# A change to a kernel

A Trainium2 kernel in raw Bass. Each change is traced through the code before it is run; then its result is given, and at the end why.

## The inputs

From the reference program:

~~~python
kernel_name = 'mk_perceiver_d1_seqx_r2_53ed5f'
~~~

The reference program's inputs, by name, type and shape:

~~~text
x: float32 [8, 64, 512]
ctx_1024: float32 [8, 1601, 512]
L0_xattn_Wq: float32 [512, 512]
L0_xattn_bq: float32 [512]
L0_xattn_Wk: float32 [512, 512]
L0_xattn_bk: float32 [512]
L0_xattn_Wv: float32 [512, 512]
L0_xattn_bv: float32 [512]
L0_xattn_Wo: float32 [512, 512]
L0_xattn_bo: float32 [512]
L0_attn_Wl: float32 [512, 512]
L0_attn_Wr: float32 [512, 512]
L0_attn_att_l: float32 [1, 64]
L0_attn_att_r: float32 [1, 64]
L0_attn_Wf: float32 [512, 512]
L0_attn_ln_gamma: float32 [512]
L0_attn_ln_beta: float32 [512]
L0_ffn_router_w: float32 [8, 512]
L0_ffn_router_b: float32 [8]
L0_ffn_w1: float32 [8, 4096, 512]
L0_ffn_b1: float32 [8, 4096]
L0_ffn_w2: float32 [8, 512, 2048]
L0_ffn_b2: float32 [8, 512]
~~~

## The kernel

This version passes the check below. Parts that the changes do not touch are left out, as marked.

~~~python
import concourse.bass as bass
from concourse import mybir
from contextlib import ExitStack
F32 = mybir.dt.float32
I32 = mybir.dt.int32
U32 = mybir.dt.uint32
ALU = mybir.AluOpType
ACT = mybir.ActivationFunctionType
AX = mybir.AxisListType
P = 128
B, S, D = 8, 64, 512
KEYS = 1601
TOK = B * S
T = TOK // P
KD = D // P
JF = KEYS // P
REST = KEYS - JF * P
J = JF + 1
H, HD = 8, 64
E, FF = 8, 2048
M2 = FF // P
W = 64
CH_MAX = 2 * TOK // W + E
PAIRS = B // 2
NC = (KEYS + 511) // 512
NCOLS = [min(512, KEYS - n * 512) for n in range(NC)]
PIECES = 4
SCALE = 1.0 / float(D / 16) ** 0.5
EPS = 1e-5
LOWEST = -3.0e38
class Order:
    def __init__(self, eng, sem, base=0):
        self.eng, self.sem, self.base, self.n = eng, sem, base, 0
    def step(self, ins):
        self.n += 1
        ins.then_inc(self.sem, 1)
        return self.n
    def settle(self, n=None):
        self.eng.wait_ge(self.sem, self.base + (self.n if n is None else n))
    def link(self, ins):
        self.step(ins)
        self.settle()
def perceiver_layer(nc, x, ctx_in, ctxT_in_, wq, bq, wk, bk, wv, bv, wo, bo, wl, wr, att_l, att_r, wf, gamma, beta,
                    rw, rb, w1, b1, w2, b2, out):
    es = ExitStack()
    def sem(name):
        return es.enter_context(nc.semaphore(name))
# ... lines 48 to 54 stand in the diff
        base_i = es.enter_context(nc.sbuf_tensor("base_i", [P, E + 1], I32))
        dest_i = es.enter_context(nc.sbuf_tensor("dest_i", [P, 2, T], I32))
        rows_in = nc.dram_tensor("rows_in", [(CH_MAX + 2) * W, D], F32, kind="Internal").ap()
        rows_out = nc.dram_tensor("rows_out", [(CH_MAX + 2) * W, D], F32, kind="Internal").ap()
        def area(start, *shape):
# ... lines 60 to 66 stand in the diff
            names = "abcd"[:len(shape)]
            return v.rearrange(f"p ({' '.join(names)}) -> p {' '.join(names)}",
                               **dict(zip(names[1:], shape[1:])))
        W1A, W2A, W1B = 0, NW1, NW1 + NW2
        w1buf = [area(W1A, PIECES, 2, KD, 512), area(W1B, PIECES, 2, KD, 512)]
        w2buf = area(W2A, M2, D)
        NT = 2 * KD * KEYS
# ... lines 74 to 141 stand in the diff
        cnt, chs, basef = take(E), take(E), take(E + 1)
        cmp7, cmp9 = take(E, 7), take(E + 1, E)
        endC = at
        at = shared
        b1_s = [take(PIECES, 512) for _ in range(2)]
        cols = take(D)
        b2_s = [cols[0:W, :], take(D)[0:W, :]]
        yrow = cols[W:P, :]
        xg = take(D)[0:W, :]
        xgT = take(KD, W)
        glu = [xn[:, 2, :], take(512)]
# ... lines 153 to 189 stand in the diff
        zero_ok, filled = sem("zero_ok"), sem("filled")
        scattered = sem("scattered")
        w1_in = [[sem(f"w1_in{i}_{n}") for n in range(PIECES)] for i in range(2)]
        w2_in = [sem(f"w2_in{n}") for n in range(2)]
        bias_in = [sem(f"bias_in{i}") for i in range(2)]
# ... lines 195 to 200 left out
        passed = {e.engine: sem(f"passed_{n}") for n, e in (("pe", nc.tensor), ("pool", nc.gpsimd), ("dve", nc.vector))}
        block = es.enter_context(nc.Block())
        def hold(eng, sem_, value):
            eng.wait_ge(sem_, value)
            eng.sem_inc(passed[eng.engine], 1)
        def chunk_range(eng, e):
            lo = eng.value_load(base_i[0:1, bass.ds(e, 1)], min_val=0, max_val=CH_MAX - 1)
            hi = eng.value_load(base_i[0:1, bass.ds(e + 1, 1)], min_val=1, max_val=CH_MAX)
            return lo, hi
# ... lines 210 to 216 stand in the diff
                o_ = n * 2 * KD * 512
                w_ = 2 * KD * NCOLS[n]
                sp.dma_start(ctxT[n].rearrange("p a k c -> p (a k c)"),
                             ctxT_in_[bass.ds(i, 1), :, o_:o_ + w_].rearrange("o p c -> (o p) c")).then_inc(ctxT_in[n], 16)
            def load_rows(i):
                for a_ in range(2):
                    rows = ctx_in[bass.ds(i * 2 + a_, 1), :, :].rearrange("o k d -> (o k) d")
                    sp.dma_start(ctx[a_][:, 0:JF, :],
                                 rows[0:JF * P, :].rearrange("(p j) d -> p j d", j=JF)).then_inc(ctx_in_s, 16)
# ... lines 226 to 234 stand in the diff
                    sp.wait_ge(sc_done, i * NC + (n + 1 - NC))
                    load_turned(i, n)
                sp.wait_ge(av_done, i)
                load_rows(i)
            def load_biases(e, r):
                for a_ in range(2):
                    sp.dma_start(b1_s[r][a_ * W:(a_ + 1) * W, :, :].rearrange("p q c -> p (q c)"),
                                 b1[bass.ds(e, 1), a_, :].rearrange("o c -> (o c)").partition_broadcast(W)).then_inc(bias_in[r], 16)
                sp.dma_start(b2_s[r], b2[bass.ds(e, 1), :].rearrange("o c -> (o c)").partition_broadcast(W)).then_inc(bias_in[r], 16)
# ... lines 244 to 248 left out
            def load_down(e):
                for n in range(2):
                    sp.dma_start(w2buf[:, n * (M2 // 2):(n + 1) * (M2 // 2), :].rearrange("p m d -> p (m d)"),
                                 w2[bass.ds(e, 1), :, n * (NW2 // 2):(n + 1) * (NW2 // 2)].rearrange("o p c -> (o p) c"))\
                      .then_inc(w2_in[n], 16)
            sp.wait_ge(av_done, PAIRS)
# ... lines 255 to 266 stand in the diff
                    _, hi = chunk_range(sp, ep * 2 + r)
                    sp.wait_ge(down_done, hi)
                    load_down(ep * 2 + (r + 1))
                    sp.wait_ge(yrow_ok, hi)
                    load_biases(ep * 2 + (r + 2), r)
                    load_weights(ep * 2 + (r + 2), r)
            _, hi = chunk_range(sp, E - 2)
            sp.wait_ge(down_done, hi)
# ... lines 275 to 280 left out
        def _(pool):
# ... lines 282 to 301 left out
            o.link(g.affine_select(out=place, in_=place, compare_op=ALU.not_equal, fill=1.0, base=-S,
                                   pattern=[[-1, S]], channel_multiplier=1))
            for i in range(2):
# ... lines 305 to 344 stand in the diff
            for k in range(2):
                for t in range(T):
                    pool.indirect_dma_start(
                        out=rows_in, out_offset=bass.IndirectOffsetOnAxis(ap=dest_i[:, k, t:t + 1].bitcast(U32), axis=0),
                        in_=xn[:, t, :], in_offset=None).then_inc(scattered, 16)
            pool.wait_ge(gate_ok, 1)
            pool.wait_ge(scattered, 16 * 2 * T)
# ... lines 352 to 363 left out
            for t in range(T):
                for k in range(2):
                    pool.indirect_dma_start(
                        out=got[:, k, t, :], out_offset=None, in_=rows_out,
                        in_offset=bass.IndirectOffsetOnAxis(ap=dest_i[:, k, t:t + 1].bitcast(U32), axis=0)).then_inc(got_in[t], 16)
        @block.scalar
        def _(act):
            a = nc.scalar
            for dst, src in ((bq_s, bq), (bk_s, bk), (bv_s, bv)):
                act.dma_start(dst, src).then_inc(small_in, 16)
            act.dma_start(rw_s, rw).then_inc(small_in, 16)
            act.dma_start(bo_s, bo.partition_broadcast(P)).then_inc(wide_in, 16)
# ... lines 376 to 381 stand in the diff
                             ACT.Copy).then_inc(xnT_ok, 1)
            act.wait_ge(small_in, 16 * 7)
            for m in range(KD):
                act.wait_ge(q_done, m + 1)
                a.activation(qT[:, m, :], bank[(0, 1, 6, 7)[m]][:, :], ACT.Identity,
                             bias=bq_s[:, m:m + 1]).then_inc(qT_ok, 1)
            for m in range(KD):
                act.wait_ge(qk_done, m + 1)
# ... lines 390 to 433 stand in the diff
                for u in range(2):
                    act.wait_ge(lin_ok, c * 2 + (u + 1))
                    a.activation(glu[u], glu[u], ACT.Silu).then_inc(silu_ok, 1)
                    act.wait_ge(hidt_done, c * 2 + (u + 1))
                    a.activation(hidT[:, u, :, :], bank[5 + u][:, :].rearrange("p (c n) -> p c n", c=4),
                                 ACT.Copy).then_inc(hidT_ok, 1)
        @block.tensor
        def _(pe):
            mm = nc.tensor.matmul
            def tr(dst, src, n=P):
                return nc.tensor.transpose(dst, src, ident[0:n, 0:n])
            def blocks(dst, lhs, rhs):
                for k in range(KD):
                    ins = mm(dst, lhs(k), rhs(k), start=(k == 0), stop=(k == KD - 1))
                return ins
            pe.wait_ge(const_ok, 1)
            for t in range(T):
                pe.wait_ge(xn_ok, t + 1)
                for k in range(KD):
                    ins = tr(bank[2 + t][:, k * P:(k + 1) * P], xn[:, t, k * P:(k + 1) * P])
# ... lines 454 to 462 left out
                    .then_inc(qk_done, 1)
            for t in range(T):
                ins = blocks(bank[0][:, t:t + 1], lambda k: qT[:, k, t * P:(t + 1) * P], lambda k: bk_s[:, k:k + 1])
# ... lines 466 to 558 stand in the diff
                mm(bank[5][:, t * E:(t + 1) * E], below, both[:, t, :], start=True, stop=(t == 0))
                for u in range(t):
                    mm(bank[5][:, t * E:(t + 1) * E], ones, both[:, u, :], start=False, stop=(u == t - 1))
            for t in range(T):
                ins = mm(bank[5][:, T * E:(T + 1) * E], ones, both[:, t, :], start=(t == 0), stop=(t == T - 1))
            ins.then_inc(rank_done, 1)
            def turn_rows(n):
                hold(pe, xg_in, n)
                for k in range(KD):
                    ins = tr(bank[7][:, k * W:(k + 1) * W], xg[:, k * P:(k + 1) * P], W)
                ins.then_inc(xgt_done, 1)
            def up(r, q):
                for k in range(KD):
                    for a_ in range(2):
                        ins = mm(bank[q][a_ * W:(a_ + 1) * W, :], xgT[:, k, :], w1buf[r][:, q, a_, k, :],
# ... lines 574 to 607 left out
                            down(1, n)
        @block.vector
# ... lines 610 to 711 stand in the diff
            o.link(v.tensor_tensor(lg, bank[4][:, 0:T * E].rearrange("p (t e) -> p t e", t=T), wideT(rb_s), ALU.add))
            def pick(src, best, hot):
# ... lines 714 to 775 left out
def kernel(**inputs):
# ... lines 777 to 785 left out
    b1 = a["L0_ffn_b1"].reshape(E, 2, 2, 2, 512)
# ... lines 787 to 810 left out
    ins, args = {}, []
    for name, arr in arrays.items():
        arr = np.ascontiguousarray(arr)
        ins[f"in_{name}"] = arr
        args.append(nc.dram_tensor(f"in_{name}", arr.shape, mybir.dt.from_np(arr.dtype), kind="ExternalInput").ap())
    args.append(nc.dram_tensor("out", (TOK, D), F32, kind="ExternalOutput").ap())
# ... lines 817 to 819 left out
~~~

## The check

Each version is built for the chip and then run in the instruction-level simulator with its race detector on. The run must end, and the outputs must be finite and agree with the reference within bounds. A version can fail by a data race, a semaphore race, a deadlock, NaN or inf, wrong values, a read of memory that it has not written, or a refusal by the build. The simulator fills memory that was never written with NaN and refuses most reads of bytes that still belong to an earlier tile.

## Change 1, to the kernel above

~~~diff
--- before.py
+++ after.py
@@ -48,7 +48,7 @@
     with es:
         NW1 = M2 * 2 * KD * P
         NW2 = M2 * D
-        NARENA = 53100
+        NARENA = 53184
         arena = es.enter_context(nc.sbuf_tensor("arena", [P, NARENA], F32))
         psum = es.enter_context(nc.psum_tensor("psum", [P, 8 * 512], F32))
         bank = [psum[:, i * 512:(i + 1) * 512] for i in range(8)]
@@ -60,7 +60,7 @@
             n = 1
             for s in shape:
                 n *= s
-            assert start + n <= NARENA
+            assert start + n <= NARENA, start + n
             v = arena[:, start:start + n]
             if len(shape) == 1:
                 return v
@@ -74,68 +74,54 @@
         NCTX = J * D
         ctxT = [area(n * 2 * KD * 512, 2, KD, NCOLS[n]) for n in range(NC)]
         ctx = [area(NT + i * NCTX, J, D) for i in range(2)]
-        at = NT
-        wq_s = area(at, KD, D)
-        wk_s = area(at + KD * D, KD, D)
-        xnT = area(at + 2 * KD * D, KD, TOK)
-        qT = area(at + 3 * KD * D, KD, TOK)
-        NB = KD * D
-        att_tmp = area(W1B, 4, 512)
-        assert NT + 2 * NCTX <= W1B + 2048
-        at = W1B + 2048
-        wv_s, wo_s, wl_s, wr_s, wf_s = (area(at + i * NB, KD, D) for i in range(5))
-        aT = area(at + 5 * NB, KD, TOK)
-        qkT = area(at + 6 * NB, KD, TOK)
-        vT = qkT
-        hT = aT
-        fr = wv_s.rearrange("p k d -> p (k d)").rearrange("p (t d) -> p t d", t=T)
-        hsT = vT
-        xT = hT
-        assert 7 * NB + 2048 <= NW1
-        at = W1B + NW1
+        at = NT + 2 * NCTX
         def take(*shape):
             nonlocal at
-            v = area(at, *shape)
             n = 1
-            for s in shape:
-                n *= s
+            for d_ in shape:
+                n *= d_
             at += n
-            return v
+            return area(at - n, *shape)
+        wv_s, wo_s, wl_s, wr_s, wf_s = (take(KD, D) for _ in range(5))
+        wq_s, wk_s, xnT, qT = wl_s, wr_s, wf_s, wo_s
+        qkT = take(KD, TOK)
+        x2T = qkT
+        pr = take(KEYS)
+        bo_s = pr[:, 0:D]
+        ao = take(D)
+        place = take(S)
+        same = take(P)
+        zeros = take(P)
+        assert at <= W1B + NW1, at
+        at = W1B + NW1
         xres = take(T, D)
         xn = take(T, D)
-        h_nat = xn
         ident = take(P)
-        ones = take(P)
-        same = take(P)
-        below = take(P)
-        place = take(S)
-        bq_s, bk_s, bv_s = take(KD), take(KD), take(KD)
-        iota = take(E)
-        over = take(7)
-        tri = take(E + 1, E)
-        rb_s = take(E)
-        rw_s = take(KD, E)
-        attl_s, attr_s = take(HD), take(HD)
-        stats, mv, rstd = take(T, 6), take(T, 2), take(T)
-        half = take(1)
         gate = take(2, T)
         shared = at
-        pr = take(KEYS)
-        prT = take(J, P)
+        gamma_s, beta_s = take(D), take(D)
         qp = take(KD, P)
-        ao = take(D)
+        v_nat, vT, h_nat, hT, fr, att_p = take(D), take(KD, P), take(D), take(KD, P), take(D), take(D)
+        wide = [take(D) for _ in range(2)]
+        yn, hsT = fr, vT
+        aT = hT
+        ones = take(P)
+        below = take(P)
+        bq_s, bk_s, bv_s = take(KD), take(KD), take(KD)
+        iota, over, tri = take(E), take(7), take(E + 1, E)
+        rb_s, rw_s = take(E), take(KD, E)
+        attl_s, attr_s = take(HD), take(HD)
+        stats, mv, rstd, half = take(T, 6), take(T, 2), take(T), take(1)
         bkq = take(T)
         bkq1, mx, mxr, nb, den, rec = (take(1) for _ in range(6))
-        bo_s = take(D)
-        zeros = take(D)
+        sl, sr, slm, srx = take(H), take(H), take(H), take(2)
+        lg = take(T, E)
+        over_prT = at
+        prT = take(J, P)
         endB = at
-        at = shared
-        lk = [take(D) for _ in range(2)]
-        spread = [take(2, H, S) for _ in range(1)][0]
-        gamma_s, beta_s = take(D), take(D)
-        sl, sr, slm, srx = take(T, H), take(T, H), take(T, H), take(2)
-        mxl = take(P)
-        lg, eq, cand, oh1, oh2, lg2, both, rank = (take(T, E) for _ in range(8))
+        at = over_prT
+        mxl = wide[0][:, 0:P]
+        eq, cand, oh1, oh2, lg2, both, rank = (take(T, E) for _ in range(7))
         top = take(2, T)
         idx, ew, wsum = take(T), take(T), take(T)
         dst_f = take(2, T)
@@ -153,37 +139,36 @@
         hid = [xn[:, 3, :], take(512)]
         hidT = xn[:, 0:2, :].rearrange("p u (c n) -> p u c n", c=4)
         endD = at
-        print("SBUF floats", endB, endC, endD)
         assert max(endB, endC, endD) <= NARENA, (endB, endC, endD)
         got = area(W1A, 2, T, D)
-        x_in = sem("x_in")
+        x_in = [sem(f"x_in{t}") for t in range(T)]
         wqk_in = sem("wqk_in")
         small_in = sem("small_in")
-        wide_in = sem("wide_in")
+        wide_in, gb_in = sem("bo_in"), sem("gamma_beta_in")
         ctxT_in = [sem(f"ctxT_in{n}") for n in range(NC)]
         ctx_in_s = sem("ctx_in")
         wc_in = sem("wc_in")
         const_ok = sem("const_ok")
         p_order, v_order, a_order = sem("p_order"), sem("v_order"), sem("a_order")
-        rstd_ok = sem("rstd_ok")
-        var_ok = sem("var_ok")
-        xn_ok = sem("xn_ok")
-        xb_ok = sem("xb_ok")
+        var_ok = [sem(f"var{n}_ok") for n in range(4)]
+        rstd_ok = [sem(f"rstd{n}_ok") for n in range(4)]
+        xn_ok, xb_ok = sem("xn_ok"), sem("xb_ok")
         xt_done, xnT_ok = sem("xt_done"), sem("xnT_ok")
         q_done, qT_ok = sem("q_done"), sem("qT_ok")
         qk_done, qkT_ok = sem("qk_done"), sem("qkT_ok")
         bkq_done, bkq_ok = sem("bkq_done"), sem("bkq_ok")
         qp_ok, sc_done, row_order, nb_ok, exp_ok = sem("qp_ok"), sem("sc_done"), sem("row_order"), sem("nb_ok"), sem("exp_ok")
-        prt_done, prt_act, prt_dve = sem("prt_done"), sem("prt_act"), sem("prt_dve")
+        prt_done, prT_ok = sem("prt_done"), sem("prT_ok")
         av_done, rec_ok, ao_ok, at_done, aT_ok = sem("av_done"), sem("rec_ok"), sem("ao_ok"), sem("at_done"), sem("aT_ok")
-        v_done, vT_ok = sem("v_done"), sem("vT_ok")
+        v_done, v_ok, vt_done, vT_ok = sem("v_done"), sem("v_ok"), sem("vt_done"), sem("vT_ok")
         o_done, x1_ok = sem("o_done"), sem("x1_ok")
         h_ok, ht_done, hT_ok = sem("h_ok"), sem("ht_done"), sem("hT_ok")
-        f_done, fr_ok = sem("f_done"), sem("fr_ok")
-        srs_ok, srT_done, mxl_ok, srm_done = sem("srs_ok"), sem("srT_done"), sem("mxl_ok"), sem("srm_done")
+        fl_done, fr_done, fr_ok = sem("fl_done"), sem("fr_done"), sem("fr_ok")
+        side_order, sr_ok, srT_done, mxl_ok, srm_done = sem("side_order"), sem("sr_ok"), sem("srT_done"), sem("mxl_ok"), sem("srm_done")
         spread_ok, st_done, arg_ok, pexp_ok = sem("spread_ok"), sem("st_done"), sem("arg_ok"), sem("pexp_ok")
         pden_done, pn_ok, hs_done, hsT_ok = sem("pden_done"), sem("pn_ok"), sem("hs_done"), sem("hsT_ok")
-        wf_done, yn_ok, x2_ok = sem("wf_done"), sem("yn_ok"), sem("x2_ok")
+        wf_done, yn_ok, g_order, x2_ok = sem("wf_done"), sem("yn_ok"), sem("g_order"), sem("x2_ok")
+        n_order, y_free = sem("n_order"), sem("y_free")
         xn2_ok, x2t_done, xT_ok = sem("xn2_ok"), sem("x2t_done"), sem("xT_ok")
         lg_done, top_ok, ew_ok, hot_ok, rank_done = sem("lg_done"), sem("top_ok"), sem("ew_ok"), sem("hot_ok"), sem("rank_done")
         base_ok, dest_ok, gate_ok = sem("base_ok"), sem("dest_ok"), sem("gate_ok")
@@ -210,7 +195,7 @@
         @block.sync
         def _(sp):
             for t in range(T):
-                sp.dma_start(xres[:, t, :], x[t * P:(t + 1) * P, :]).then_inc(x_in, 16)
+                sp.dma_start(xres[:, t, :], x[t * P:(t + 1) * P, :]).then_inc(x_in[t], 16)
             sp.dma_start(wq_s, wq).then_inc(wqk_in, 16)
             sp.dma_start(wk_s, wk).then_inc(wqk_in, 16)
             def load_turned(i, n):
@@ -226,9 +211,10 @@
                     sp.dma_start(ctx[a_][0:REST, JF, :], rows[JF * P:KEYS, :]).then_inc(ctx_in_s, 16)
             for n in range(NC):
                 load_turned(0, n)
+            load_rows(0)
+            sp.dma_start(wv_s, wv).then_inc(wc_in, 16)
             sp.wait_ge(bkq_done, 1)
-            load_rows(0)
-            for src, dst in ((wv, wv_s), (wo, wo_s), (wl, wl_s), (wr, wr_s), (wf, wf_s)):
+            for src, dst in ((wo, wo_s), (wl, wl_s), (wr, wr_s), (wf, wf_s)):
                 sp.dma_start(dst, src).then_inc(wc_in, 16)
             with sp.Fori(1, PAIRS) as i:
                 for n in range(NC):
@@ -255,12 +241,8 @@
             load_weights(0, 0)
             load_down(0)
             sp.wait_ge(lg_done, T)
-            sp.wait_ge(pn_ok, T)
+            sp.wait_ge(filled, 32 * ((CH_MAX + 2) * W // P))
             load_weights(1, 1)
-            sp.wait_ge(gate_ok, 1)
-            sp.wait_ge(scattered, 16 * 2 * T)
-            load_biases(0, 0)
-            load_biases(1, 1)
             sp.wait_ge(base_ok, 1)
             with sp.Fori(0, E // 2 - 1) as ep:
                 for r in range(2):
@@ -305,40 +287,47 @@
                 o.link(g.memset(same[i * S:(i + 1) * S, i * S:(i + 1) * S], 1.0))
             for e in range(1, E + 1):
                 o.link(g.memset(tri[:, e, 0:e], 1.0))
-            o.settle()
             g.memset(zeros, 0.0).then_inc(const_ok, 1)
-            pool.wait_ge(const_ok, 1)
-            for n in range((CH_MAX + 2) * W // P):
-                pool.dma_start(rows_in[n * P:(n + 1) * P, :], zeros).then_inc(filled, 16)
-                pool.dma_start(rows_out[n * P:(n + 1) * P, :], zeros).then_inc(filled, 16)
-            def layer_rstd(n):
-                pool.wait_ge(var_ok, n + 1)
-                g.tensor_tensor(rstd[:, n % T:n % T + 1], mv[:, n % T, 1:2], half, ALU.pow).then_inc(rstd_ok, 1)
+            def layer_rstd(kind, n, col):
+                pool.wait_ge(var_ok[kind], n + 1)
+                g.tensor_tensor(rstd[:, col:col + 1], mv[:, col, 1:2], half, ALU.pow).then_inc(rstd_ok[kind], 1)
             for n in range(T):
-                layer_rstd(n)
+                layer_rstd(0, n, n)
             pool.wait_ge(wide_in, 16)
             for t in range(T):
                 pool.wait_ge(xn_ok, t + 1)
                 g.tensor_tensor(xres[:, t, :], xres[:, t, :], bo_s, ALU.add).then_inc(xb_ok, 1)
             def queries(i):
                 g.tensor_copy(qp, qkT[:, :, bass.ds(i * P, P)]).then_inc(qp_ok, 1)
+            def tile_rows(ap, t):
+                return ap[:, bass.ds(t, 1), :].rearrange("p o d -> p (o d)")
+            def tile_c(t, more):
+                layer_rstd(1, t, 1)
+                if more:
+                    pool.wait_ge(sc_done, t * NC + 2 * NC)
+                    queries(t + 2)
+                layer_rstd(2, t, 2)
+                og = Order(pool, g_order, t * 2)
+                pool.wait_ge(yn_ok, t + 1)
+                og.link(g.tensor_tensor(yn, yn, gamma_s, ALU.mult))
+                og.link(g.tensor_tensor(yn, yn, beta_s, ALU.add))
+                rows = tile_rows(xres, t)
+                g.tensor_tensor(rows, rows, yn, ALU.add).then_inc(x2_ok, 1)
+                layer_rstd(3, t, 3)
             pool.wait_ge(qkT_ok, KD)
             queries(0)
-            with pool.Fori(1, PAIRS) as i:
-                pool.wait_ge(sc_done, i * NC)
-                queries(i)
-            for n in range(T, 3 * T):
-                layer_rstd(n)
-            for t in range(T):
-                pool.wait_ge(yn_ok, t + 1)
-                if t == 0:
-                    pool.wait_ge(wide_in, 48)
-                buf = xn[:, t, :]
-                o.link(g.tensor_tensor(buf, buf, gamma_s, ALU.mult))
-                o.link(g.tensor_tensor(buf, buf, beta_s, ALU.add))
-                g.tensor_tensor(xres[:, t, :], xres[:, t, :], buf, ALU.add).then_inc(x2_ok, 1)
-            for n in range(3 * T, 4 * T):
-                layer_rstd(n)
+            pool.wait_ge(sc_done, NC)
+            queries(1)
+            pool.wait_ge(gb_in, 32)
+            with pool.Fori(0, PAIRS - 2) as t:
+                tile_c(t, True)
+            tile_c(PAIRS - 2, False)
+            pool.wait_ge(const_ok, 1)
+            wide_zeros = zeros.unsqueeze(1).to_broadcast([P, KD, P])
+            for n in range((CH_MAX + 2) * W // P):
+                for table in (rows_in, rows_out):
+                    pool.dma_start(table[n * P:(n + 1) * P, :].rearrange("p (k c) -> p k c", k=KD), wide_zeros).then_inc(filled, 16)
+            tile_c(PAIRS - 1, False)
             pool.wait_ge(filled, 32 * ((CH_MAX + 2) * W // P))
             pool.wait_ge(dest_ok, 1)
             pool.wait_ge(xn2_ok, T)
@@ -376,6 +365,8 @@
             act.dma_start(rb_s, rb.partition_broadcast(P)).then_inc(small_in, 16)
             act.dma_start(attl_s, att_l.partition_broadcast(P)).then_inc(small_in, 16)
             act.dma_start(attr_s, att_r.partition_broadcast(P)).then_inc(small_in, 16)
+            act.dma_start(gamma_s, gamma.partition_broadcast(P)).then_inc(gb_in, 16)
+            act.dma_start(beta_s, beta.partition_broadcast(P)).then_inc(gb_in, 16)
             for t in range(T):
                 act.wait_ge(xt_done, t + 1)
                 a.activation(xnT[:, :, t * P:(t + 1) * P], bank[2 + t][:, :].rearrange("p (k c) -> p k c", k=KD),
@@ -390,44 +381,62 @@
                 a.activation(qkT[:, m, :], bank[2 + m][:, :], ACT.Copy).then_inc(qkT_ok, 1)
             act.wait_ge(bkq_done, 1)
             a.activation(bkq, bank[0][:, 0:T], ACT.Copy).then_inc(bkq_ok, 1)
-            with act.Fori(0, PAIRS) as i:
+            def wide_exp(i):
                 act.wait_ge(nb_ok, i + 1)
                 a.activation(pr, psum[:, 0:KEYS], ACT.Exp, bias=nb, scale=SCALE, accum_out=den).then_inc(exp_ok, 1)
-                for n in (0, 2):
+            def turned_exps(i):
+                for n in range(NC):
                     act.wait_ge(prt_done, i * NC + (n + 1))
-                    a.activation(prT[:, 4 * n:4 * n + 4, :], bank[4][:, :].rearrange("p (j c) -> p j c", j=4),
-                                 ACT.Copy).then_inc(prt_act, 1)
-                act.wait_ge(at_done, i + 1)
-                a.activation(aT[:, :, bass.ds(i * P, P)], bank[7][:, :].rearrange("p (k c) -> p k c", k=KD),
-                             ACT.Copy).then_inc(aT_ok, 1)
-            act.wait_ge(aT_ok, PAIRS)
-            act.dma_start(gamma_s, gamma.partition_broadcast(P)).then_inc(wide_in, 16)
-            act.dma_start(beta_s, beta.partition_broadcast(P)).then_inc(wide_in, 16)
-            for m in range(KD):
-                act.wait_ge(v_done, m + 1)
-                a.activation(vT[:, m, :], bank[m][:, :], ACT.Identity, bias=bv_s[:, m:m + 1]).then_inc(vT_ok, 1)
-            for t in range(T):
-                act.wait_ge(ht_done, t + 1)
-                a.activation(hT[:, :, t * P:(t + 1) * P], bank[t][:, :].rearrange("p (k c) -> p k c", k=KD),
-                             ACT.Copy).then_inc(hT_ok, 1)
-            for t in range(T):
-                act.wait_ge(f_done, 2 * t + 2)
-                a.activation(fr[:, t, :], bank[t][:, :], ACT.Copy).then_inc(fr_ok, 1)
-            for t in range(T):
+                    if n < NC - 1:
+                        ins = a.activation(prT[:, 4 * n:4 * n + 4, :], bank[n].rearrange("p (j c) -> p j c", j=4), ACT.Copy)
+                    else:
+                        ins = a.activation(prT[0:REST, JF, :], bank[n][0:REST, 0:P], ACT.Copy)
+                    ins.then_inc(prT_ok, 1)
+            def turned(dst, src, done, n, ok):
+                act.wait_ge(done, n)
+                a.activation(dst, src.rearrange("p (k c) -> p k c", k=KD), ACT.Copy).then_inc(ok, 1)
+            def values(t):
+                act.wait_ge(v_done, t + 1)
+                a.activation(v_nat, bank[5], ACT.Copy).then_inc(v_ok, 1)
+                act.wait_ge(vt_done, t + 1)
+                for k in range(KD):
+                    ins = a.activation(vT[:, k, :], bank[6][:, k * P:(k + 1) * P], ACT.Identity, bias=bv_s[:, k:k + 1])
+                ins.then_inc(vT_ok, 1)
+                turned(hT, bank[5], ht_done, t + 1, hT_ok)
+            def right_side(t):
+                act.wait_ge(fr_done, t + 1)
+                a.activation(fr, bank[7], ACT.Copy).then_inc(fr_ok, 1)
+            def heads(t):
                 act.wait_ge(arg_ok, t + 1)
-                a.activation(att_tmp[:, t, :], att_tmp[:, t, :], ACT.Exp).then_inc(pexp_ok, 1)
-            for t in range(T):
-                for b2_ in range(2):
-                    act.wait_ge(hs_done, 2 * t + b2_ + 1)
-                    a.activation(hsT[:, :, t * P + b2_ * S:t * P + (b2_ + 1) * S],
-                                 bank[4 + 2 * (t % 2) + b2_][:, 0:KD * S].rearrange("p (k c) -> p k c", k=KD),
-                                 ACT.Copy).then_inc(hsT_ok, 1)
-            for t in range(T):
-                act.wait_ge(x2t_done, t + 1)
-                a.activation(xT[:, :, t * P:(t + 1) * P], bank[t][:, :].rearrange("p (k c) -> p k c", k=KD),
-                             ACT.Copy).then_inc(xT_ok, 1)
+                a.activation(att_p, att_p, ACT.Exp).then_inc(pexp_ok, 1)
+                act.wait_ge(hs_done, t + 1)
+                for b_ in range(2):
+                    ins = a.activation(hsT[:, :, b_ * S:(b_ + 1) * S], bank[6 + b_][:, 0:KD * S].rearrange("p (k c) -> p k c", k=KD), ACT.Copy)
+                ins.then_inc(hsT_ok, 1)
+            wide_exp(0)
+            turned_exps(0)
+            turned(aT, bank[7], at_done, 1, aT_ok)
+            with act.Fori(1, PAIRS) as i:
+                values(i - 1)
+                wide_exp(i)
+                right_side(i - 1)
+                turned_exps(i)
+                heads(i - 1)
+                turned(aT, bank[7], at_done, i + 1, aT_ok)
+            values(PAIRS - 1)
+            right_side(PAIRS - 1)
+            heads(PAIRS - 1)
+            for t in range(T):
+                turned(x2T[:, :, t * P:(t + 1) * P], bank[(0, 1, 2, 3)[t]], x2t_done, t + 1, xT_ok)
             act.wait_ge(top_ok, 1)
             a.activation(ew, ew, ACT.Exp).then_inc(ew_ok, 1)
+            act.wait_ge(gate_ok, 1)
+            act.wait_ge(scattered, 16 * 2 * T)
+            for e in range(2):
+                for a_ in range(2):
+                    act.dma_start(b1_s[e][a_ * W:(a_ + 1) * W, :, :].rearrange("p q c -> p (q c)"),
+                                  b1[e, a_, :].partition_broadcast(W)).then_inc(bias_in[e], 16)
+                act.dma_start(b2_s[e], b2[e, :].partition_broadcast(W)).then_inc(bias_in[e], 16)
             act.wait_ge(base_ok, 1)
             total = act.value_load(base_i[0:1, E:E + 1], min_val=1, max_val=CH_MAX)
             with act.Fori(0, total) as c:
@@ -466,93 +475,110 @@
             ins.then_inc(bkq_done, 1)
             pe.wait_ge(qkT_ok, KD)
             pe.wait_ge(bkq_ok, 1)
-            with pe.Fori(0, PAIRS) as i:
-                hold(pe, qp_ok, i + 1)
-                for n in range(NC):
-                    hold(pe, ctxT_in[n], i * 16 + 16)
-                    for k in range(KD):
-                        for a_ in range(2):
-                            ins = mm(psum[a_ * S:(a_ + 1) * S, n * 512:n * 512 + NCOLS[n]], qp[:, k, a_ * S:(a_ + 1) * S],
-                                     ctxT[n][:, a_, k, :], start=(k == 0), stop=(k == KD - 1))
-                    ins.then_inc(sc_done, 1)
+            def scores(i, n):
+                hold(pe, ctxT_in[n], i * 16 + 16)
+                for k in range(KD):
+                    for a_ in range(2):
+                        ins = mm(psum[a_ * S:(a_ + 1) * S, n * 512:n * 512 + NCOLS[n]], qp[:, k, a_ * S:(a_ + 1) * S],
+                                 ctxT[n][:, a_, k, :], start=(k == 0), stop=(k == KD - 1))
+                ins.then_inc(sc_done, 1)
+            def turn_exps(i):
                 hold(pe, exp_ok, i + 1)
                 for n in range(NC):
-                    if n >= 2:
-                        hold(pe, (prt_act, prt_dve)[n % 2], i * 2 + 1)
                     for j in range(4 * n, min(4 * n + 4, J)):
                         w_ = REST if j == JF else P
-                        ins = tr(bank[4 + n % 2][0:w_, (j % 4) * P:(j % 4 + 1) * P], pr[:, j * P:j * P + w_])
+                        ins = tr(bank[n][0:w_, (j % 4) * P:(j % 4 + 1) * P], pr[:, j * P:j * P + w_])
                     ins.then_inc(prt_done, 1)
-                hold(pe, ctx_in_s, i * 64 + 64)
-                for j in range(J):
+            def weigh(i, js):
+                for j in js:
+                    if j == 0:
+                        hold(pe, ctx_in_s, i * 64 + 64)
                     if j % 4 == 0:
-                        n = j // 4
-                        hold(pe, (prt_act, prt_dve)[n % 2], i * 2 + (n // 2 + 1))
+                        hold(pe, prT_ok, i * NC + (j // 4 + 1))
                     w_ = REST if j == JF else P
                     for a_ in range(2):
-                        ins = mm(bank[6][a_ * S:(a_ + 1) * S, :], prT[0:w_, j, a_ * S:(a_ + 1) * S], ctx[a_][0:w_, j, :],
+                        ins = mm(bank[4][a_ * S:(a_ + 1) * S, :], prT[0:w_, j, a_ * S:(a_ + 1) * S], ctx[a_][0:w_, j, :],
                                  start=(j == 0), stop=(j == J - 1))
-                ins.then_inc(av_done, 1)
-                hold(pe, ao_ok, i + 1)
+                    if j == J - 1:
+                        ins.then_inc(av_done, 1)
+            def turn(dst, src, ok, n, done):
+                hold(pe, ok, n)
                 for k in range(KD):
-                    ins = tr(bank[7][:, k * P:(k + 1) * P], ao[:, k * P:(k + 1) * P])
-                ins.then_inc(at_done, 1)
-            pe.wait_ge(aT_ok, PAIRS)
+                    ins = tr(dst[:, k * P:(k + 1) * P], src[:, k * P:(k + 1) * P])
+                ins.then_inc(done, 1)
+            def project(dst, lhsT, w_, ok, n, done):
+                hold(pe, ok, n)
+                blocks(dst, lambda k: lhsT[:, k, :], lambda k: w_[:, k, :]).then_inc(done, 1)
+            def step_bc(i, b, c):
+                t = i - 1
+                if b:
+                    hold(pe, qp_ok, i + 1)
+                    scores(i, 0)
+                if c:
+                    hold(pe, y_free, t + 1)
+                    project(bank[5], aT, wv_s, aT_ok, t + 1, v_done)
+                if b:
+                    scores(i, 1)
+                if c:
+                    turn(bank[6], v_nat, v_ok, t + 1, vt_done)
+                if b:
+                    scores(i, 2)
+                if c:
+                    project(bank[7], vT, wo_s, vT_ok, t + 1, o_done)
+                if b:
+                    scores(i, 3)
+                if c:
+                    turn(bank[5], h_nat, h_ok, t + 1, ht_done)
+                    project(bank[6], hT, wl_s, hT_ok, t + 1, fl_done)
+                    blocks(bank[7], lambda k: hT[:, k, :], lambda k: wr_s[:, k, :]).then_inc(fr_done, 1)
+                if b:
+                    turn_exps(i)
+                if c:
+                    hold(pe, sr_ok, t + 1)
+                    tr(bank[5][0:H, 0:P], sr).then_inc(srT_done, 1)
+                if b:
+                    weigh(i, range(0, 2))
+                if c:
+                    hold(pe, mxl_ok, t + 1)
+                    mm(bank[5][:, 256:256 + H], mxl[0:H, :], ident[0:H, 0:H], start=True, stop=True).then_inc(srm_done, 1)
+                if b:
+                    weigh(i, range(2, 5))
+                if c:
+                    hold(pe, spread_ok, t + 1)
+                    for n in range(2):
+                        ins = mm(bank[6 + n], same, wide[n], start=True, stop=True)
+                    ins.then_inc(st_done, 1)
+                if b:
+                    weigh(i, range(5, 8))
+                if c:
+                    hold(pe, pexp_ok, t + 1)
+                    mm(bank[5], same, att_p, start=True, stop=True).then_inc(pden_done, 1)
+                if b:
+                    weigh(i, range(8, 10))
+                if c:
+                    hold(pe, pn_ok, t + 1)
+                    for h in range(H):
+                        for b_ in range(2):
+                            q = (h % 2) * HD
+                            ins = mm(bank[6 + b_][q:q + HD, (h // 2) * S:(h // 2 + 1) * S],
+                                     fr[b_ * S:(b_ + 1) * S, h * HD:(h + 1) * HD],
+                                     att_p[b_ * S:(b_ + 1) * S, h * S:(h + 1) * S], start=True, stop=True)
+                    ins.then_inc(hs_done, 1)
+                if b:
+                    weigh(i, range(10, J))
+                if c:
+                    project(bank[5], hsT, wf_s, hsT_ok, t + 1, wf_done)
+                if b:
+                    turn(bank[7], ao, ao_ok, i + 1, at_done)
+            step_bc(0, True, False)
             pe.wait_ge(wc_in, 16 * 5)
-            for m in range(KD):
-                blocks(bank[m][:, :], lambda k: wv_s[:, k, m * P:(m + 1) * P], lambda k: aT[:, k, :]).then_inc(v_done, 1)
-            pe.wait_ge(vT_ok, KD)
-            for t in range(T):
-                blocks(bank[4 + t][:, :], lambda k: vT[:, k, t * P:(t + 1) * P], lambda k: wo_s[:, k, :]).then_inc(o_done, 1)
-            for t in range(T):
-                pe.wait_ge(h_ok, t + 1)
-                for k in range(KD):
-                    ins = tr(bank[t][:, k * P:(k + 1) * P], h_nat[:, t, k * P:(k + 1) * P])
-                ins.then_inc(ht_done, 1)
-            for t in range(T):
-                pe.wait_ge(hT_ok, t + 1)
-                blocks(bank[4 + t][:, :], lambda k: hT[:, k, t * P:(t + 1) * P], lambda k: wl_s[:, k, :]).then_inc(f_done, 1)
-                blocks(bank[t][:, :], lambda k: hT[:, k, t * P:(t + 1) * P], lambda k: wr_s[:, k, :]).then_inc(f_done, 1)
-            for t in range(T):
-                pe.wait_ge(srs_ok, t + 1)
-                tr(bank[4 + t][0:H, 0:P], sr[:, t, :]).then_inc(srT_done, 1)
-                pe.wait_ge(mxl_ok, t + 1)
-                mm(bank[4 + t][:, 256:256 + H], mxl[0:H, :], ident[0:H, 0:H], start=True, stop=True).then_inc(srm_done, 1)
-            def self_scores(t):
-                pe.wait_ge(spread_ok, t + 1)
-                if t == 0:
-                    pe.wait_ge(fr_ok, T)
-                mm(bank[0][:, :], same, spread[:, 0, :, :].rearrange("p h n -> p (h n)"), start=True, stop=True)
-                mm(bank[1][:, :], same, spread[:, 1, :, :].rearrange("p h n -> p (h n)"), start=True, stop=True).then_inc(st_done, 1)
-            def self_weigh(t):
-                pe.wait_ge(pexp_ok, t + 1)
-                mm(bank[2 + t % 2][:, :], same, att_tmp[:, t, :], start=True, stop=True).then_inc(pden_done, 1)
-                pe.wait_ge(pn_ok, t + 1)
-                if t >= 2:
-                    pe.wait_ge(hsT_ok, 2 * (t - 1))
-                for b_ in range(2):
-                    for h in range(H):
-                        q = (h % 2) * HD
-                        ins = mm(bank[4 + 2 * (t % 2) + b_][q:q + HD, (h // 2) * S:(h // 2 + 1) * S],
-                                 fr[b_ * S:(b_ + 1) * S, t, h * HD:(h + 1) * HD],
-                                 att_tmp[b_ * S:(b_ + 1) * S, t, h * S:(h + 1) * S], start=True, stop=True)
-                    ins.then_inc(hs_done, 1)
-            self_scores(0)
-            for t in range(T):
-                if t + 1 < T:
-                    self_scores(t + 1)
-                self_weigh(t)
-            for t in range(T):
-                pe.wait_ge(hsT_ok, 2 * t + 2)
-                blocks(bank[t][:, :], lambda k: hsT[:, k, t * P:(t + 1) * P], lambda k: wf_s[:, k, :]).then_inc(wf_done, 1)
-            for t in range(T):
-                pe.wait_ge(xn2_ok, t + 1)
-                for k in range(KD):
-                    ins = tr(bank[t][:, k * P:(k + 1) * P], xn[:, t, k * P:(k + 1) * P])
-                ins.then_inc(x2t_done, 1)
-            for t in range(T):
+            with pe.Fori(1, PAIRS) as i:
+                step_bc(i, True, True)
+            step_bc(PAIRS, False, True)
+            for t in range(T):
+                turn(bank[t], xn[:, t, :], xn2_ok, t + 1, x2t_done)
                 pe.wait_ge(xT_ok, t + 1)
-                blocks(bank[4][:, t * E:(t + 1) * E], lambda k: xT[:, k, t * P:(t + 1) * P], lambda k: rw_s[:, k, :])\
+                blocks(bank[4][:, t * E:(t + 1) * E], lambda k: x2T[:, k, t * P:(t + 1) * P], lambda k: rw_s[:, k, :])\
                     .then_inc(lg_done, 1)
             pe.wait_ge(hot_ok, 1)
             for t in range(T):
@@ -610,102 +636,123 @@
         def _(dve):
             v = nc.vector
             o = Order(dve, v_order)
-            def norm_stats(n, src):
-                t = n % T
-                o.link(v.bn_stats(stats[:, t, :], src))
-                o.link(v.bn_aggr(mv[:, t, :], stats[:, t, :]))
-                v.tensor_scalar(mv[:, t, 1:2], mv[:, t, 1:2], EPS, None, ALU.add).then_inc(var_ok, 1)
-            def normalise(n, dst, src):
-                t = n % T
-                dve.wait_ge(rstd_ok, n + 1)
-                return v.tensor_scalar(dst, src, mv[:, t, 0:1], rstd[:, t:t + 1], ALU.subtract, ALU.mult)
-            for t in range(T):
-                if t == 0:
-                    dve.wait_ge(x_in, 16 * T)
-                norm_stats(t, xres[:, t, :])
-            for t in range(T):
-                normalise(t, xn[:, t, :], xres[:, t, :]).then_inc(xn_ok, 1)
-            dve.wait_ge(bkq_ok, 1)
-            with dve.Fori(0, PAIRS) as i:
+            def norm_stats(kind, col, src, oc):
+                dve.sem_inc(passed[dve.engine], 1)
+                oc.link(v.bn_stats(stats[:, col, :], src))
+                dve.sem_inc(passed[dve.engine], 1)
+                oc.link(v.bn_aggr(mv[:, col, :], stats[:, col, :]))
+                v.tensor_scalar(mv[:, col, 1:2], mv[:, col, 1:2], EPS, None, ALU.add).then_inc(var_ok[kind], 1)
+            def normalise(kind, n, col, dst, src):
+                dve.wait_ge(rstd_ok[kind], n + 1)
+                return v.tensor_scalar(dst, src, mv[:, col, 0:1], rstd[:, col:col + 1], ALU.subtract, ALU.mult)
+            for t in range(T):
+                dve.wait_ge(x_in[t], 16)
+                norm_stats(0, t, xres[:, t, :], o)
+                if t:
+                    normalise(0, t - 1, t - 1, xn[:, t - 1, :], xres[:, t - 1, :]).then_inc(xn_ok, 1)
+            normalise(0, T - 1, T - 1, xn[:, T - 1, :], xres[:, T - 1, :]).then_inc(xn_ok, 1)
+            def tile_rows(ap, t):
+                return ap[:, bass.ds(t, 1), :].rearrange("p o d -> p (o d)")
+            def row_max(i):
                 ob = Order(dve, row_order, i * 3)
                 ob.link(v.tensor_copy(bkq1, bkq[:, bass.ds(i, 1)]))
-                dve.wait_ge(sc_done, i * NC + NC)
+                hold(dve, sc_done, i * NC + NC)
                 ob.link(v.tensor_reduce(mx, psum[:, 0:KEYS], AX.X, ALU.max))
                 ob.link(v.tensor_tensor(mxr, mx, bkq1, ALU.add))
                 v.tensor_scalar(nb, bkq1, mxr, SCALE, ALU.subtract, ALU.mult).then_inc(nb_ok, 1)
+            def row_recip(i):
                 dve.wait_ge(exp_ok, i + 1)
                 v.reciprocal(rec, den).then_inc(rec_ok, 1)
-                for n in (1, 3):
-                    dve.wait_ge(prt_done, i * NC + (n + 1))
-                    if n == 1:
-                        v.tensor_copy(prT[:, 4:8, :], bank[5][:, :].rearrange("p (j c) -> p j c", j=4)).then_inc(prt_dve, 1)
-                    else:
-                        v.tensor_copy(prT[0:REST, JF, :], bank[5][0:REST, 0:P]).then_inc(prt_dve, 1)
-                dve.wait_ge(av_done, i + 1)
-                dve.wait_ge(rec_ok, i + 1)
-                v.tensor_scalar(ao, bank[6][:, :], rec, None, ALU.mult).then_inc(ao_ok, 1)
-            for t in range(T):
-                dve.wait_ge(o_done, t + 1)
-                dve.wait_ge(xb_ok, t + 1)
-                o.link(v.tensor_tensor(xres[:, t, :], bank[4 + t][:, :], xres[:, t, :], ALU.add))
-                norm_stats(T + t, xres[:, t, :])
-                normalise(T + t, xn[:, t, :], xres[:, t, :]).then_inc(h_ok, 1)
-            for t in range(T):
-                for side, (att, dst) in enumerate(((attl_s, sl), (attr_s, sr))):
-                    tmp = lk[side]
-                    if side:
-                        dve.wait_ge(fr_ok, t + 1)
-                        o.link(v.scalar_tensor_tensor(out=tmp, in0=fr[:, t, :], scalar=0.01, in1=fr[:, t, :],
-                                                      op0=ALU.mult, op1=ALU.max))
-                    else:
-                        dve.wait_ge(f_done, 2 * t + 1)
-                        o.link(v.tensor_scalar(tmp, bank[4 + t][:, :], 0.01, None, ALU.mult))
-                        o.link(v.tensor_tensor(tmp, bank[4 + t][:, :], tmp, ALU.max))
-                    th = tmp.rearrange("p (h d) -> p h d", h=H)
-                    o.link(v.tensor_tensor(th, th, att.unsqueeze(1).to_broadcast([P, H, HD]), ALU.mult))
-                    ins = v.tensor_reduce(dst[:, t, :], th, AX.X, ALU.add)
-                    if side:
-                        ins.then_inc(srs_ok, 1)
-                    else:
-                        o.step(ins)
-            o.settle()
-            for t in range(T):
+            def attended(i):
+                hold(dve, av_done, i + 1)
+                hold(dve, rec_ok, i + 1)
+                v.tensor_scalar(ao, bank[4], rec, None, ALU.mult).then_inc(ao_ok, 1)
+            def add_cross(t):
+                on = Order(dve, n_order, t * 9)
+                hold(dve, o_done, t + 1)
+                rows = tile_rows(xres, t)
+                on.link(v.tensor_tensor(rows, bank[7], rows, ALU.add))
+                norm_stats(1, 1, rows, on)
+                normalise(1, t, 1, h_nat, rows).then_inc(h_ok, 1)
+            def side(t, n):
+                os_ = Order(dve, side_order, t * 10 + 4 * n)
+                tmp = wide[n]
+                if n:
+                    dve.wait_ge(fr_ok, t + 1)
+                    os_.link(v.scalar_tensor_tensor(out=tmp, in0=fr, scalar=0.01, in1=fr, op0=ALU.mult, op1=ALU.max))
+                else:
+                    dve.wait_ge(fl_done, t + 1)
+                    os_.link(v.tensor_scalar(tmp, bank[6], 0.01, None, ALU.mult))
+                    os_.link(v.tensor_tensor(tmp, bank[6], tmp, ALU.max))
+                th = tmp.rearrange("p (h d) -> p h d", h=H)
+                att = (attl_s, attr_s)[n]
+                os_.link(v.tensor_tensor(th, th, att.unsqueeze(1).to_broadcast([P, H, HD]), ALU.mult))
+                ins = v.tensor_reduce((sl, sr)[n], th, AX.X, ALU.add)
+                if n:
+                    ins.then_inc(sr_ok, 1)
+                else:
+                    os_.link(ins)
+            def spread_left(t):
+                os_ = Order(dve, side_order, t * 10 + 6)
                 dve.wait_ge(srT_done, t + 1)
-                o.link(v.tensor_reduce(srx[0:H, :], bank[4 + t][0:H, 0:P].rearrange("h (b m) -> h b m", b=2), AX.X, ALU.max))
+                os_.link(v.tensor_reduce(srx[0:H, :], bank[5][0:H, 0:P].rearrange("h (b m) -> h b m", b=2), AX.X, ALU.max))
                 v.tensor_copy(mxl[0:H, :].rearrange("h (b m) -> h b m", b=2),
                               srx[0:H, :].unsqueeze(2).to_broadcast([H, 2, S])).then_inc(mxl_ok, 1)
                 dve.wait_ge(srm_done, t + 1)
-                o.link(v.tensor_tensor(slm[:, t, :], sl[:, t, :], bank[4 + t][:, 256:256 + H], ALU.add))
-            def spread_left(t):
-                if t:
-                    dve.wait_ge(st_done, t)
-                wide = place.unsqueeze(1).to_broadcast([P, H, S])
-                o.link(v.tensor_tensor(spread[:, 0, :, :], sl[:, t, :].unsqueeze(2).to_broadcast([P, H, S]), wide, ALU.mult))
-                v.tensor_tensor(spread[:, 1, :, :], slm[:, t, :].unsqueeze(2).to_broadcast([P, H, S]), wide, ALU.mult)\
+                os_.link(v.tensor_tensor(slm, sl, bank[5][:, 256:256 + H], ALU.add))
+                mask = place.unsqueeze(1).to_broadcast([P, H, S])
+                os_.link(v.tensor_tensor(wide[0].rearrange("p (h n) -> p h n", h=H), sl.unsqueeze(2).to_broadcast([P, H, S]), mask, ALU.mult))
+                v.tensor_tensor(wide[1].rearrange("p (h n) -> p h n", h=H), slm.unsqueeze(2).to_broadcast([P, H, S]), mask, ALU.mult)\
                     .then_inc(spread_ok, 1)
-            spread_left(0)
-            for t in range(T):
+            def exponents(t):
+                os_ = Order(dve, side_order, t * 10 + 9)
                 dve.wait_ge(st_done, t + 1)
-                dst = att_tmp[:, t, :]
-                o.link(v.tensor_tensor(dst.rearrange("p (h n) -> p h n", h=H),
-                                       bank[0][:, :].rearrange("p (h n) -> p h n", h=H),
-                                       sr[:, t, :].unsqueeze(2).to_broadcast([P, H, S]), ALU.add))
-                v.tensor_tensor(dst, dst, bank[1][:, :], ALU.subtract).then_inc(arg_ok, 1)
-                if t + 1 < T:
-                    dve.wait_ge(arg_ok, t + 1)
-                    spread_left(t + 1)
+                os_.link(v.tensor_tensor(att_p.rearrange("p (h n) -> p h n", h=H), bank[6].rearrange("p (h n) -> p h n", h=H),
+                                         sr.unsqueeze(2).to_broadcast([P, H, S]), ALU.add))
+                v.tensor_tensor(att_p, att_p, bank[7], ALU.subtract).then_inc(arg_ok, 1)
+            def shares(t):
+                on = Order(dve, n_order, t * 9 + 3)
                 dve.wait_ge(pden_done, t + 1)
-                o.link(v.reciprocal(lk[t % 2], bank[2 + t % 2][:, :]))
-                v.tensor_tensor(dst, dst, lk[t % 2], ALU.mult).then_inc(pn_ok, 1)
-            for t in range(T):
+                on.link(v.reciprocal(wide[0], bank[5]))
+                v.tensor_tensor(att_p, att_p, wide[0], ALU.mult).then_inc(pn_ok, 1)
+            def add_self(t):
+                on = Order(dve, n_order, t * 9 + 4)
                 dve.wait_ge(wf_done, t + 1)
-                o.link(v.tensor_tensor(xn[:, t, :], bank[t][:, :], xn[:, t, :], ALU.add))
-                norm_stats(2 * T + t, xn[:, t, :])
-                normalise(2 * T + t, xn[:, t, :], xn[:, t, :]).then_inc(yn_ok, 1)
-            for t in range(T):
-                dve.wait_ge(x2_ok, t + 1)
-                norm_stats(3 * T + t, xres[:, t, :])
-                normalise(3 * T + t, xn[:, t, :], xres[:, t, :]).then_inc(xn2_ok, 1)
+                on.link(v.tensor_tensor(yn, bank[5], h_nat, ALU.add))
+                dve.sem_inc(y_free, 1)
+                norm_stats(2, 2, yn, on)
+                normalise(2, t, 2, yn, yn).then_inc(yn_ok, 1)
+                hold(dve, x2_ok, t + 1)
+                rows = tile_rows(xres, t)
+                norm_stats(3, 3, rows, on)
+                normalise(3, t, 3, tile_rows(xn, t), rows).then_inc(xn2_ok, 1)
+            dve.wait_ge(bkq_ok, 1)
+            dve.wait_ge(small_in, 16 * 7)
+            dve.sem_inc(y_free, 1)
+            row_max(0)
+            row_recip(0)
+            attended(0)
+            dve.wait_ge(xb_ok, T)
+            with dve.Fori(1, PAIRS) as i:
+                t = i - 1
+                add_cross(t)
+                row_max(i)
+                side(t, 0)
+                row_recip(i)
+                side(t, 1)
+                spread_left(t)
+                exponents(t)
+                shares(t)
+                attended(i)
+                add_self(t)
+            t = PAIRS - 1
+            add_cross(t)
+            side(t, 0)
+            side(t, 1)
+            spread_left(t)
+            exponents(t)
+            shares(t)
+            add_self(t)
             dve.wait_ge(lg_done, T)
             wideE = lambda ap: ap.unsqueeze(2).to_broadcast([P, T, E])
             wideT = lambda ap: ap.unsqueeze(1).to_broadcast([P, T, E])
~~~

### Trace

1. Hunks, in order.
- NARENA 53100 to 53184; assert text.
- SBUF layout: wq, wk, xnT, qT now alias wl, wr, wf, wo; x2T aliases qkT; bo_s aliases pr; yn aliases fr; hsT aliases vT; aT aliases hT; mxl aliases wide[0].
- Semaphores: per-tile `x_in`, per-kind `var_ok`/`rstd_ok`, new `y_free`, `n_order`, `side_order`, `g_order`, `gb_in`.
- SP: `load_rows(0)` and wv move before `bkq_done`; first biases move to ACT; `filled` is waited.
- Pool: fills move late; `tile_c` per tile.
- ACT, PE, DVE: the self-attention of tile i-1 is interleaved with cross-attention of pair i, banks 0-3 scores, 4 weighted sum, 5-7 the rest.

2. Space. NT = 2\*4\*1601 = 12808, NCTX = 13\*512 = 6656, so `at` starts at 26120. Five weights give 36360, qkT 38408, pr 40009, ao 40521, place 40585, same 40713, zeros 40841, against `W1B + NW1` = 40960. Then xres, xn, ident, gate reach 45192; gamma, beta 46216; qp 46728; six 512s 49800; wide 50824; ones, below 51080; the small ones to lg 51452; prT 53116 = endB. endD: 45192 + 4096 + 3\*512 + 256 + 1024 = 52104. All are under 53184. In bytes: 53184\*4 = 212736, plus base_i 36 and dest_i 32 gives 212804, with padding to 32 at most 212832. The Trainium skill gives about 208 KiB usable, 212992. It fits, narrowly.

3. Do the new aliases lose data early? wo, wl, wr, wf are loaded after `sp.wait_ge(bkq_done, 1)`; bkq is the last reader of qT, and wq, wk, xnT were read by earlier matmuls, which the skill says complete in program order. wv and ctx now lie on nothing that is live. bo_s in pr: Pool reads it in the xb adds, then `queries(0)`; the first write of pr, `wide_exp(0)`, needs `nb_ok`, hence `sc_done`, hence `qp_ok`. Each Q7 core does its share in order, so the adds are finished.

4. Late overlays. `load_weights(1, 1)` covers 24576 to 40960, with place, same, zeros, x2T. `lg_done` T closes x2T and all earlier PE reads, and place through the chain; `filled` 32\*13 = 416 closes the zero DMAs. `load_weights(0,0)` and `load_down(0)` sit behind `av_done` PAIRS. The ACT-issued biases fill 45192 and up (gamma to wide) after `gate_ok` and `scattered`. xgT now covers ones and below, but its writer follows `xgt_done`, issued after the rank matmuls on PE. Several later lines here are left out.

5. Order counters. `n_order`: add_cross 1+2 = 3; shares base t\*9+3, one; add_self base t\*9+4: 1+2+2 = 5; total 9. `side_order`: side 0 four, side 1 two (base +4), spread_left three (base +6), exponents one (base +9); total 10. `row_order` 3 per pair, `g_order` 2 per tile. At t = 3, add_self ends at 27+9 = 36, matching all increments. No base is off.

6. Does the loop deadlock? Trip i = 1: PE scores(1,0) needs `qp_ok` 2 from `queries(1)` after `sc_done` 4, and `y_free` 1 from DVE before `row_max(0)`. v, vt, o alternate with ACT `values(0)`. DVE add_cross(0) takes `o_done` 1 and gives `var_ok[1]` 1; Pool's `layer_rstd(1, 0, 1)` answers before it waits `sc_done` 8. `h_ok` lets PE transpose h, ACT makes hT, PE makes fl and fr. DVE `row_max(1)` gives `nb_ok` 2; ACT wide_exp(1), right_side(0), then turned_exps(1), whose `prt_done` comes from PE before PE waits `sr_ok`. DVE side 0, row_recip (`exp_ok` 2), side 1 (`fr_ok` 1) give `sr_ok`. The rest runs srT, mxl, srm, spread, st, arg, pexp, pden, pn, hs, hsT, wf in both engines' order. attended(1) precedes add_self(0) on DVE, and PE ends weighing before wf. No circle.

7. Middle and last trips. i = 2: PE holds `y_free` 2, given in add_self(0) after the settled read of bank 5. `queries(2)` follows `sc_done` 8, `queries(3)` follows 12. Pool's loop has t = 0, 1; `tile_c(2, False)`, fills, `tile_c(3, False)`. `step_bc(PAIRS, False, True)` needs `aT_ok` 4, from trip 3. Counts of `x2_ok`, `yn_ok`, `rstd_ok[3]` reach 4.

8. Banks 5-7. Bank 5 goes v, ht, srT, srm, pden, wf. The writer of ht has waited `v_ok`; srT has waited `hT_ok`; srm waits `mxl_ok`, set after the linked reduce of srT; pden waits `pexp_ok`, after the slm read; wf waits `hsT_ok`, which descends from `pn_ok`. Bank 6 goes vt (`vT_ok`), fl (`spread_ok` after side 0), st (`pn_ok`), hs (`hsT_ok`). Bank 7 goes o, read by add_cross; fr follows `hT_ok`, descended from `h_ok`; then st after `spread_ok`, hs, and ao after `hsT_ok`. No shared bank is touched without a wait.

9. Banks 0-4: transposes overwrite scores after `exp_ok`, which follows the maximum too; scores(i+1) follow the `prT_ok` waits up to j = 12; bank 4 is rewritten after `ao_ok`. In hs, `b_` picks both row tile and bank, so two row tiles never share one bank.

10. Buffer reuse. aT = hT: hT is written after `ht_done`, past the v product; aT(i) after `at_done`, past fl and fr. yn = fr: written after `wf_done`; ACT rewrites fr at t+1 after `fr_done`, descended from `h_ok` t+2, past `x2_ok`. wide[0] carries side 0, mxl, spread, reciprocal; each next write follows a settle, `srm_done` or `st_done`. mv and rstd columns 1, 2, 3 are rewritten only after the `rstd_ok` wait and the next var.

11. ACT emits four vT pieces and increments on the last only. Could an earlier piece be late? The skill calls the ScalarE queue strict FIFO, though it states completion order expressly only for matmuls. The consumer is another engine and waits for `vT_ok`, and the queue is strict FIFO, so the last increment closes it reasonably.

12. Values. v_nat is aT.T @ wv without bias, and `bias=bv_s[:, k:k + 1]` is added after the transpose, when features are partitions. bo is in xres before `xb_ok` T. The bias of expert e, `b1[e, a_, :]`, equals the former slice. `to_broadcast` zeros is a repeated source, which the DMA page permits.

13. Weighing: nothing certain was found. Remaining risks are the narrow space, left-out lines that may name a changed buffer, and many register-valued waits in loops. The riskiest new access is wv's product into bank 5 while add_self of the earlier tile still runs; `hold(pe, y_free, t + 1)` against `dve.sem_inc(y_free, 1)` after the settled read closes it. The forecast is a pass.

Verdict before the run: it passes the check (chance of passing: 75 in 100).

### Result

The version passed the check.

## Why change 1 passed

A near version failed with a data race:

~~~text
PsumBankConflict: PSUM bank conflict (core 0): PE WRITE(psum) and the earlier DVE READ(psum) both use PSUM bank 5, partitions 0-31, and nothing orders them: the earlier instruction is DVE instruction #50 and engine PE is only synchronized with DVE instructions through #49.
Prior Instruction I-1782 : DVE TensorTensor wait:S[wf_done]>=R[DVE_DVE___fori_1652_i_snap_1655] out=[dt.float32@arena_set+46728:[[53184, 128], [1, 512]]] in=[dt.float32@psum_set+2560:[[4096, 128], [1, 512]], dt.float32@arena_set+47752:[[53184, 128], [1, 512]]] op=AluOpType.add  update:S[n_order]++1
[cut]
~~~

From that version to this one:

~~~diff
--- before.py
+++ after.py
@@ -104,5 +104,5 @@
         v_nat, vT, h_nat, hT, fr, att_p = take(D), take(KD, P), take(D), take(KD, P), take(D), take(D)
         wide = [take(D) for _ in range(2)]
-        yn, hsT = v_nat, vT
+        yn, hsT = fr, vT
         aT = hT
         ones = take(P)
@@ -169,5 +169,5 @@
         pden_done, pn_ok, hs_done, hsT_ok = sem("pden_done"), sem("pn_ok"), sem("hs_done"), sem("hsT_ok")
         wf_done, yn_ok, g_order, x2_ok = sem("wf_done"), sem("yn_ok"), sem("g_order"), sem("x2_ok")
-        n_order = sem("n_order")
+        n_order, y_free = sem("n_order"), sem("y_free")
         xn2_ok, x2t_done, xT_ok = sem("xn2_ok"), sem("x2t_done"), sem("xT_ok")
         lg_done, top_ok, ew_ok, hot_ok, rank_done = sem("lg_done"), sem("top_ok"), sem("ew_ok"), sem("hot_ok"), sem("rank_done")
@@ -242,4 +242,5 @@
             load_down(0)
             sp.wait_ge(lg_done, T)
+            sp.wait_ge(filled, 32 * ((CH_MAX + 2) * W // P))
             load_weights(1, 1)
             sp.wait_ge(base_ok, 1)
@@ -515,4 +516,5 @@
                     scores(i, 0)
                 if c:
+                    hold(pe, y_free, t + 1)
                     project(bank[5], aT, wv_s, aT_ok, t + 1, v_done)
                 if b:
@@ -718,4 +720,5 @@
                 dve.wait_ge(wf_done, t + 1)
                 on.link(v.tensor_tensor(yn, bank[5], h_nat, ALU.add))
+                dve.sem_inc(y_free, 1)
                 norm_stats(2, 2, yn, on)
                 normalise(2, t, 2, yn, yn).then_inc(yn_ok, 1)
@@ -726,4 +729,5 @@
             dve.wait_ge(bkq_ok, 1)
             dve.wait_ge(small_in, 16 * 7)
+            dve.sem_inc(y_free, 1)
             row_max(0)
             row_recip(0)
~~~

Bank 5 is where this schedule could most easily break. At the end of a trip PE writes `wf_done`'s product there and DVE reads it in `on.link(v.tensor_tensor(yn, bank[5], h_nat, ALU.add))`. On the next trip PE writes `project(bank[5], aT, wv_s, aT_ok, t + 1, v_done)`. `aT_ok` descends from `ao_ok`, which DVE gives in attended(i), before the add in add_self, and `queries(t + 2)` is issued before Pool waits for `yn_ok`, so neither proves that DVE's read is over.

The near version lacked `y_free`. Its message names a DVE add waiting on `wf_done`, writing arena 46728 (v_nat, then also yn) and reading 47752 (h_nat) and PSUM offset 2560, which is bank 5. PE was synchronized only through DVE #49, and the add is #50. The PE instruction's id is not printed; the v product is the likely writer.

Here `on.link` settles the add before `dve.sem_inc(y_free, 1)`, and `hold(pe, y_free, t + 1)` holds the product back. The increment before `row_max(0)` admits tile 0. The PSUM page states the deciding rule: accesses by two engines to one bank and quadrant must be guarded by a semaphore.

`yn, hsT = fr, vT` also matters: `y_free` fires before yn is finished with, so it would not protect a yn in v_nat from ACT's next write (not run alone).

On a chip. No chip run of this version is shown, and a pass in the simulator leaves that open.

The trace in hindsight. The forecast was right. Steps 7 and 13 decided it: `y_free` 2 at i = 2 is given after the settled bank 5 read, and PE holds for it before the v product.

Step 6 is false in "PE scores(1,0) needs `qp_ok` 2 ... and `y_free` 1". Of the two, only `qp_ok` gates `scores(i, 0)`; `hold(pe, y_free, t + 1)` comes after it and gates the v product.

The space sums (53116, 52104, 212832 bytes), the order counts (9, 10, 36) and the `filled` value 416 recount correctly. Steps 4 and 12 rested partly on left-out lines. The pass settles the build's space limit and the absence of deadlock, for the simulator only.

To carry over. When two stages are interleaved over shared PSUM banks, follow each bank's last reader in one trip to its first writer in the next, and find a wait descending from that read. Check also that an early release covers only the bank and not an SBUF buffer still in use.
